# A change to a kernel

A Trainium2 kernel in raw Bass for eight cores. Each change is traced through the code before it is run; then its result is given, and at the end why.

## The inputs

From the reference program:

~~~python
kernel_name = 'mk_recurrent_d1_jaxref_1024_746985'
def setup_inputs(seed: int = 0):
    np.random.seed(seed)
    _w = jnp.asarray
    def _L0_attn_setup():
        import jax, jax.numpy as jnp
        import numpy as np
        N, B, C = (288, 64, 1024)
        H = 16
        P_PER_TASK = 4
        NUM_TASKS = 7
        def _prompt_mask(n, p, num_tasks, dtype):
            P = (num_tasks + 1) * p
            r = jnp.arange(n)[:, None]
            c = jnp.arange(n)[None, :]
            blocked = (c < P) & ~((r < P) & (r >= c // p * p))
            return jnp.where(blocked, -jnp.inf, 0.0).astype(dtype)
        key = jax.random.key(seed)
        k1, k2, k3 = jax.random.split(key, 3)
        x = jax.random.normal(k1, (N, B, C), dtype=jnp.float32)
        Wqkv = jax.random.normal(k2, (3 * C, C), dtype=jnp.float32) * 0.02
        bqkv = jnp.zeros((3 * C,), dtype=jnp.float32)
        Wproj = jax.random.normal(k3, (C, C), dtype=jnp.float32) * 0.02
        bproj = jnp.zeros((C,), dtype=jnp.float32)
        return {'x': x, 'Wqkv': Wqkv, 'bqkv': bqkv, 'Wproj': Wproj, 'bproj': bproj}
    _L0_attn_in = _L0_attn_setup()
    def _L0_ffn_setup():
        import jax, jax.numpy as jnp
        import numpy as np
        B, S, D_IN, D_OUT, N_COMP = (4, 2048, 1024, 1024, 8)
        key = jax.random.key(seed)
        kx, ksw, kcw = jax.random.split(key, 3)
        sel_lim = (6.0 / (D_IN + D_OUT * N_COMP)) ** 0.5
        comp_lim = (6.0 / (D_OUT + D_IN)) ** 0.5
        return {'x': jax.random.normal(kx, (B, S, D_IN), dtype=jnp.float32), 'sel_w': jax.random.uniform(ksw, (D_OUT * N_COMP, D_IN), minval=-sel_lim, maxval=sel_lim, dtype=jnp.float32), 'sel_b': jnp.zeros((D_OUT * N_COMP,), dtype=jnp.float32), 'comp_w': jax.random.uniform(kcw, (N_COMP, D_OUT, D_IN), minval=-comp_lim, maxval=comp_lim, dtype=jnp.float32), 'comp_b': jnp.zeros((N_COMP, D_OUT), dtype=jnp.float32)}
    _L0_ffn_in = _L0_ffn_setup()
    _d = {
        "L0_attn_x": _L0_attn_in["x"],
        "L0_attn_Wqkv": _L0_attn_in["Wqkv"],
        "L0_attn_bqkv": _L0_attn_in["bqkv"],
        "L0_attn_Wproj": _L0_attn_in["Wproj"],
        "L0_attn_bproj": _L0_attn_in["bproj"],
        "L0_ffn_sel_w": _L0_ffn_in["sel_w"],
        "L0_ffn_sel_b": _L0_ffn_in["sel_b"],
        "L0_ffn_comp_w": _L0_ffn_in["comp_w"],
        "L0_ffn_comp_b": _L0_ffn_in["comp_b"],
    }
    _x0 = _d["L0_attn_x"]
    _d["L0_attn_x"] = jax.random.normal(jax.random.fold_in(jax.random.key(seed), 1), (4, 4096, 1024), dtype=_x0.dtype)
    del _x0
    return _d
~~~

## The kernel

This version passes the check below.

~~~python
import numpy as np
from contextlib import ExitStack
import concourse.bass as bass
import concourse.mybir as mybir
from concourse.bass_utils import run_bass_kernel_spmd
F32 = mybir.dt.float32
BF16 = mybir.dt.bfloat16
U16 = mybir.dt.uint16
AF = mybir.ActivationFunctionType
ALU = mybir.AluOpType
AX = mybir.AxisListType
NCORES = 8
NSEQ = 4
IBC = 512
NT = 16
CM = 1024
KC = 8
NC = 8
HD = 64
SCALE = float(HD) ** -0.5
NCOMP = 8
NXT = 7
NRING = 8
NQKV = 96
NH = 128
NPIECE = 24 + 2 * 64
def half_of(h):
    return h // 16, (h // 2) % 8, h % 2
def cmp_steps(h):
    oc, w, half = half_of(h)
    return oc * 14 + (w - 1) * 2 + half + 1
def av_half(p):
    return 3 + p * 120 // 128
def av_pieces(h):
    return [p for p in range(128) if av_half(p) == h]
def gate_at(h):
    g = h - 18
    if g < 0 or g % 16 > 1:
        return None
    return g // 16, g % 16
def qkv_unit(c, comp, tb):
    if c < 2:
        return tb * 6 + c * 3 + comp
    return 24 + (c - 2) * 12 + comp * 4 + tb
def build_program():
    nc = bass.Bass("TRN2", target_bir_lowering=False)
    x_h = nc.dram_tensor("x", [NSEQ, IBC, CM], F32, kind="ExternalInput").ap()
    w_h = nc.dram_tensor("w", [NPIECE, 128, 1024], F32, kind="ExternalInput").ap()
    wp_h = nc.dram_tensor("wp", [KC, 128, 1024], F32, kind="ExternalInput").ap()
    bt_h = nc.dram_tensor("btab", [128, 152], F32, kind="ExternalInput").ap()
    bp_h = nc.dram_tensor("brow", [1, 1024], F32, kind="ExternalInput").ap()
    out_h = nc.dram_tensor("out", [NSEQ, IBC, CM], F32, kind="ExternalOutput").ap()
    es0 = ExitStack()
    es_q = ExitStack()
    es_g = ExitStack()
    es_x = ExitStack()
    es_s = ExitStack()
    es_r = ExitStack()
    def sb(es, name, shape, dt):
        return es.enter_context(nc.sbuf_tensor(name, shape, dt))
    xnT = sb(es0, "xnT", [128, KC, 2048], BF16)
    ring = sb(es0, "ring", [128, NRING, KC, 128], BF16)
    Mx = sb(es0, "Mx", [128, 2, 1024], F32)
    Fs = sb(es0, "Fs", [128, 2, 2, 1024], BF16)
    Cb = sb(es0, "Cb", [128, 2, 1024], BF16)
    mask = sb(es0, "mask", [128, 2, 1024], U16)
    Aw = sb(es0, "Aw", [128, 1024], BF16)
    smd = sb(es0, "smd", [128, 1024], F32)
    smm = sb(es0, "smm", [128, 256], F32)
    smz = sb(es0, "smz", [128, 256], F32)
    smr = sb(es0, "smr", [128, 256], F32)
    abuf = sb(es0, "abuf", [128, 2, 2048], BF16)
    P2 = sb(es0, "P2", [128, 2048], BF16)
    T1 = sb(es0, "T1", [128, 1024], F32)
    ident = sb(es0, "ident", [128, 128], BF16)
    Zr = sb(es0, "Zr", [128, 254], BF16)
    ones = sb(es0, "ones", [128, 128], BF16)
    bt = sb(es0, "bt", [128, 152], F32)
    hml = sb(es0, "hml", [128, 1024], BF16)
    eps_t = sb(es0, "eps_t", [128, 1], F32)
    bn6 = sb(es0, "bn6", [128, 2, 12], F32)
    mv = sb(es0, "mv", [128, NT, 2], F32)
    std = sb(es0, "std", [128, NT], F32)
    rstd = sb(es0, "rstd", [128, NT], F32)
    nmr = sb(es0, "nmr", [128, NT], F32)
    vA = sb(es0, "vA", [128, NC + 1, 2048], BF16)
    vT = vA[:, 1:NC + 1, :]
    attnT = vA[:, 0:NC, :]
    qk = sb(es_q, "qk", [128, 3, 2, 2048], BF16)
    prod = sb(es_q, "prod", [128, 2, 2048], BF16)
    es_q.close()
    Fg = sb(es_g, "Fg", [128, NT, CM], BF16)
    xt = sb(es_x, "xt", [128, NXT, CM], F32)
    xnb = sb(es_x, "xnb", [128, 2, CM], BF16)
    es_x.close()
    wpb = sb(es_s, "wpb", [128, KC, 1024], BF16)
    sel = sb(es_r, "sel", [128, 64, 128], BF16)
    es_r.close()
    xre = sb(es_s, "xre", [128, 4, CM], F32)
    es_s.close()
    es_g.close()
    outs = abuf[:].rearrange("p a f -> p (a f)").bitcast(F32).rearrange("p (a f) -> p a f", a=2)
    bp_row = smd[0:1, :]
    bp_rest = T1[0:1, :]
    bp_hml = P2[0:1, :].rearrange("p (a f) -> p a f", a=2)
    bp_lo = Cb[0:1, 0, :]
    slot = [es0.enter_context(nc.psum_tensor(f"slot{i}", [128, 1024], F32)) for i in range(3)]
    aux = es0.enter_context(nc.psum_tensor("aux", [128, 1024], F32))
    def qkv_bank(u):
        return slot[(u % 6) // 2][:, (u % 2) * 512:(u % 2) * 512 + 512]
    def aux_bank(i):
        return aux[:, (i % 2) * 512:(i % 2) * 512 + 512]
    def sem(name):
        return es0.enter_context(nc.semaphore(name))
    const_ok = sem("const_ok")
    sel_ok = sem("sel_ok")
    bt_in = sem("bt_in")
    bp_in = sem("bp_in")
    bp_ok = sem("bp_ok")
    hml_in = sem("hml_in")
    x_in = [sem(f"x_in{i}") for i in range(NXT)]
    stat_ok = sem("stat_ok")
    var_ok = sem("var_ok")
    std_ok = sem("std_ok")
    rsq_ok = sem("rsq_ok")
    rs_ok = sem("rs_ok")
    xn_ok = sem("xn_ok")
    tr_pe = sem("tr_pe")
    tr_out = sem("tr_out")
    w_in = [sem(f"w_in{i}") for i in range(NRING)]
    qkv_pe = sem("qkv_pe")
    qkv_out = sem("qkv_out")
    prod_ok = sem("prod_ok")
    sc_pe = sem("sc_pe")
    sm_step = sem("sm_step")
    dif_ok = sem("dif_ok")
    exp_ok = sem("exp_ok")
    a_ok = sem("a_ok")
    s_pe = sem("s_pe")
    c_pe = sem("c_pe")
    s0_out = sem("s0_out")
    c_out = sem("c_out")
    mask_ok = sem("mask_ok")
    max_ok = sem("max_ok")
    cp_ok = sem("cp_ok")
    aux_pe = sem("aux_pe")
    aux_out = sem("aux_out")
    p2_ok = sem("p2_ok")
    t1_ok = sem("t1_ok")
    av_ok = sem("av_ok")
    wp_in = sem("wp_in")
    xr_in = [sem(f"xr_in{i}") for i in range(4)]
    proj_pe = sem("proj_pe")
    gate_ok = sem("gate_ok")
    out_ok = sem("out_ok")
    o_done = [sem("o_done0"), sem("o_done1")]
    def rows_of(t):
        return t // 4, slice((t % 4) * 128, (t % 4) * 128 + 128)
    def sync_program(e):
        for t in range(NT):
            nn, rows = rows_of(t)
            if t >= NXT:
                e.wait_ge(xn_ok, t - NXT + 1)
            e.dma_start(out=xt[:, t % NXT, :], in_=x_h[nn, rows, :]).then_inc(x_in[t % NXT], 16)
            if t == 3:
                e.dma_start(out=bt[:], in_=bt_h).then_inc(bt_in, 16)
                e.dma_start(out=bp_row, in_=bp_h).then_inc(bp_in, 16)
        e.wait_ge(bp_ok, 5)
        e.dma_start(out=hml[0:2, :], in_=bp_hml).then_inc(hml_in, 16)
        e.dma_start(out=hml[2:3, :], in_=bp_lo).then_inc(hml_in, 16)
        e.wait_ge(av_ok, 32)
        for t in range(NT):
            nn, rows = rows_of(t)
            if t >= 4:
                e.wait_ge(out_ok, t - 3)
            e.dma_start(out=xre[:, t % 4, :], in_=x_h[nn, rows, :]).then_inc(xr_in[t % 4], 16)
            if t >= 2:
                store_rows(e, t - 2)
        store_rows(e, NT - 2)
        store_rows(e, NT - 1)
        e.wait_ge(o_done[0], 16 * (NT // 2))
        e.wait_ge(o_done[1], 16 * (NT // 2))
    def store_rows(e, t):
        nn, rows = rows_of(t)
        e.wait_ge(out_ok, t + 1)
        e.dma_start(out=out_h[nn, rows, :], in_=outs[:, t % 2, :]).then_inc(o_done[t % 2], 16)
    def tensor_program(e):
        def weight(i):
            return ring[:, i % NRING]
        def weight_wait(i):
            e.wait_ge(w_in[i % NRING], 16 * (i // NRING + 1))
        def tile_transposes(t):
            e.wait_ge(xn_ok, t + 1)
            if t >= 2:
                e.wait_ge(tr_out, t - 1)
            bank = aux_bank(t).bitcast(BF16)
            for k in range(KC):
                tr = e.transpose(bank[:, k * 128:(k + 1) * 128], xnb[:, t % 2, k * 128:(k + 1) * 128], ident[:])
            tr.then_inc(tr_pe, 1)
        def qkv_matmuls(c, comp, tb):
            u, i = qkv_unit(c, comp, tb), c * 3 + comp
            if u >= 6:
                e.wait_ge(qkv_out, u - 5)
            for k in range(KC):
                mm = e.matmul(qkv_bank(u), weight(i)[:, k, :], xnT[:, k, tb * 512:(tb + 1) * 512],
                              start=(k == 0), stop=(k == KC - 1))
            mm.then_inc(qkv_pe, 1)
        def score_matmuls(j):
            c, n = j // 4, j % 4
            e.wait_ge(prod_ok, j + 1)
            pj = prod[:, j % 2, :].rearrange("p (m b) -> p m b", m=NSEQ)
            for bh in range(2):
                i = bh * 32 + n * 8 + c
                for mp in range(2):
                    mm = e.matmul(aux_bank(mp), Zr[:, 126 - 2 * i:254 - 2 * i],
                                  pj[:, 2 * mp:2 * mp + 2, bh * 256:bh * 256 + 256],
                                  start=(j == 0 and bh == 0), stop=(j == 31 and bh == 1))
            mm.then_inc(sc_pe, 1)
        def ffn_wait(s, h):
            if s == 0:
                e.wait_ge(qkv_out, NQKV)
            if s == 0 and h >= 2:
                e.wait_ge(c_out, h - 1)
            if s == 1 and h >= 1:
                oc, w, half = half_of(h - 1)
                if w == 0:
                    e.wait_ge(s0_out, oc * 2 + half + 1)
                else:
                    e.wait_ge(max_ok, cmp_steps(h - 1))
        def ffn_matmuls(s, h):
            oc, w, half = half_of(h)
            i = 24 + 2 * (oc * 8 + w) + s
            if half == 0:
                weight_wait(i)
            ffn_wait(s, h)
            ps = slot[(2 * h + s) % 3]
            for q in range(2):
                tok = half * 1024 + q * 512
                for k in range(KC):
                    mm = e.matmul(ps[:, q * 512:(q + 1) * 512], weight(i)[:, k, :], xnT[:, k, tok:tok + 512],
                                  start=(k == 0), stop=(k == KC - 1))
            mm.then_inc((s_pe, c_pe)[s], 1)
        def broadcast_matmul(a, p):
            j, mp, bh = p // 4, (p // 2) % 2, p % 2
            c, n = j // 4, j % 4
            i = bh * 32 + n * 8 + c
            if p == 0:
                e.wait_ge(a_ok, 1)
                e.wait_ge(sel_ok, 2)
            if a >= 2:
                e.wait_ge(aux_out, a - 1)
            e.matmul(aux_bank(a), sel[:, i, :], Aw[:, mp * 512:(mp + 1) * 512], start=True, stop=True).then_inc(aux_pe, 1)
        def gate_transposes(a, oc, half):
            e.wait_ge(cp_ok, oc * 14 + 12 + half + 1)
            e.wait_ge(aux_out, a - 1)
            bank = aux_bank(a).bitcast(BF16)
            for k in range(8):
                tr = e.transpose(bank[:, k * 128:(k + 1) * 128], Fs[:, oc % 2, half, k * 128:(k + 1) * 128], ident[:])
            tr.then_inc(aux_pe, 1)
        def proj_matmuls(t):
            s = 256 + t
            ps = slot[s % 3]
            if t == 0:
                e.wait_ge(c_out, NH - 1)
                e.wait_ge(wp_in, 16 * KC)
                e.wait_ge(av_ok, 32)
                e.wait_ge(hml_in, 32)
            elif t == 1:
                e.wait_ge(max_ok, cmp_steps(NH - 1))
            elif t == 2:
                e.wait_ge(c_out, NH)
            else:
                e.wait_ge(gate_ok, t - 2)
            for q in range(2):
                for k in range(KC):
                    e.matmul(ps[:, q * 512:(q + 1) * 512], attnT[:, k, t * 128:(t + 1) * 128],
                             wpb[:, k, q * 512:(q + 1) * 512], start=(k == 0), stop=False)
                mm = e.matmul(ps[:, q * 512:(q + 1) * 512], ones[:], hml[:, q * 512:(q + 1) * 512],
                              start=False, stop=True)
            mm.then_inc(proj_pe, 1)
        e.wait_ge(const_ok, 8)
        for t in range(4):
            tile_transposes(t)
        for tb in range(4):
            e.wait_ge(tr_out, 4 * tb + 4)
            for i in range(6):
                if tb == 0:
                    weight_wait(i)
                qkv_matmuls(i // 3, i % 3, tb)
                if tb < 3 and i in (1, 2, 4, 5):
                    tile_transposes(4 * tb + 4 + (1, 2, 4, 5).index(i))
        for c in range(2, NC):
            for comp in range(3):
                weight_wait(c * 3 + comp)
                for tb in range(4):
                    qkv_matmuls(c, comp, tb)
                    at = comp * 4 + tb
                    if c == 2 and at % 3 == 2:
                        score_matmuls(2 * (at // 3))
                        score_matmuls(2 * (at // 3) + 1)
                    elif at % 3 == 2:
                        score_matmuls((c - 1) * 4 + at // 3)
        a = 0
        for h in range(NH):
            for s in range(2):
                ffn_matmuls(s, h)
                if h == 0:
                    score_matmuls(28 + 2 * s)
                    score_matmuls(29 + 2 * s)
            for p in av_pieces(h):
                broadcast_matmul(a, p)
                a += 1
            if gate_at(h):
                gate_transposes(a, *gate_at(h))
                a += 1
        proj_matmuls(0)
        gate_transposes(a, 7, 0)
        proj_matmuls(1)
        gate_transposes(a + 1, 7, 1)
        for t in range(2, NT):
            proj_matmuls(t)
    def scalar_program(e):
        def square_root(t):
            e.wait_ge(var_ok, t + 1)
            e.activation(std[:, t:t + 1], mv[:, t, 1:2], AF.Sqrt, bias=eps_t[:]).then_inc(std_ok, 1)
        def normalize(t):
            e.wait_ge(rs_ok, t + 1)
            if t >= 2:
                e.wait_ge(tr_pe, t - 1)
            e.activation(xnb[:, t % 2, :], xt[:, t % NXT, :], AF.Identity, scale=rstd[:, t:t + 1],
                         bias=nmr[:, t:t + 1]).then_inc(xn_ok, 1)
        def qkv_evict(c, comp, tb):
            u = qkv_unit(c, comp, tb)
            e.wait_ge(qkv_pe, u + 1)
            if comp < 2 and c >= 3:
                e.wait_ge(prod_ok, (c - 2) * 4)
            dst = vT[:, c, tb * 512:(tb + 1) * 512] if comp == 2 else qk[:, c % 3, comp, tb * 512:(tb + 1) * 512]
            e.activation(dst, qkv_bank(u), AF.Identity, bias=bt[:, c * 3 + comp:c * 3 + comp + 1]).then_inc(qkv_out, 1)
        def ffn_evict(h):
            oc, w, half = half_of(h)
            if w == 0:
                e.wait_ge(s_pe, h + 1)
                if oc:
                    e.wait_ge(max_ok, cmp_steps(h - 2))
                col = 24 + oc * 8
                e.activation(Mx[:, half, :], slot[(2 * h) % 3][:], AF.Identity,
                             bias=bt[:, col:col + 1]).then_inc(s0_out, 1)
                if oc >= 2:
                    e.wait_ge(aux_pe, gate_aux[(oc - 2) * 2 + half] + 1)
                dst = Fs[:, oc % 2, half, :]
            else:
                if cmp_steps(h) > 2:
                    e.wait_ge(cp_ok, cmp_steps(h) - 2)
                dst = Cb[:, cmp_steps(h) % 2, :]
            e.wait_ge(c_pe, h + 1)
            col = 88 + oc * 8 + w
            e.activation(dst, slot[(2 * h + 1) % 3][:], AF.Identity, bias=bt[:, col:col + 1]).then_inc(c_out, 1)
        def broadcast_evict(a, p):
            j, mp, bh = p // 4, (p // 2) % 2, p % 2
            if j >= 2:
                e.wait_ge(p2_ok, j - 1)
            e.wait_ge(aux_pe, a + 1)
            dst = abuf[:, j % 2, :].rearrange("p (m b) -> p m b", m=NSEQ)
            e.copy(out=dst[:, 2 * mp:2 * mp + 2, bh * 256:bh * 256 + 256],
                   in_=aux_bank(a).rearrange("p (m b) -> p m b", m=2)).then_inc(aux_out, 1)
        def gate_evict(a, oc, half):
            e.wait_ge(aux_pe, a + 1)
            e.activation(Fg[:, half * 8:half * 8 + 8, oc * 128:(oc + 1) * 128],
                         aux_bank(a).bitcast(BF16).rearrange("p (t o) -> p t o", t=8),
                         AF.Silu).then_inc(aux_out, 1)
        gate_aux = []
        n = 0
        for h in range(NH):
            n += len(av_pieces(h))
            if gate_at(h):
                gate_aux.append(n)
                n += 1
        e.wait_ge(const_ok, 8)
        square_root(0)
        for t in range(4):
            square_root(t + 1)
            normalize(t)
        e.wait_ge(bt_in, 16)
        for tb in range(4):
            for i in range(6):
                if tb < 3 and i in (0, 1, 3, 4):
                    t = 4 * tb + 4 + (0, 1, 3, 4).index(i)
                    if t + 1 < NT:
                        square_root(t + 1)
                    normalize(t)
                qkv_evict(i // 3, i % 3, tb)
        for c in range(2, NC):
            for comp in range(3):
                for tb in range(4):
                    qkv_evict(c, comp, tb)
        e.wait_ge(hml_in, 32)
        a = 0
        for h in range(NH):
            ffn_evict(h)
            if h == 1:
                e.wait_ge(dif_ok, 1)
                e.activation(smd[:], smd[:], AF.Exp, scale=SCALE).then_inc(exp_ok, 1)
            for p in av_pieces(h):
                broadcast_evict(a, p)
                a += 1
            if gate_at(h):
                gate_evict(a, *gate_at(h))
                a += 1
        gate_evict(a, 7, 0)
        gate_evict(a + 1, 7, 1)
    def vector_program(e):
        def statistics(t):
            b = bn6[:, t % 2, :]
            e.wait_ge(x_in[t % NXT], 16 * (t // NXT + 1))
            if t >= 2:
                e.wait_ge(var_ok, t - 1)
            e.bn_stats(b[:, 0:6], xt[:, t % NXT, 0:512]).then_inc(stat_ok, 1)
            e.bn_stats(b[:, 6:12], xt[:, t % NXT, 512:1024]).then_inc(stat_ok, 1)
            e.wait_ge(stat_ok, 2 * t + 2)
            e.bn_aggr(mv[:, t, :], b).then_inc(var_ok, 1)
        def inverse_root(t):
            e.wait_ge(std_ok, t + 1)
            e.reciprocal(rstd[:, t:t + 1], std[:, t:t + 1]).then_inc(rsq_ok, 1)
            e.wait_ge(rsq_ok, t + 1)
            e.scalar_tensor_tensor(out=nmr[:, t:t + 1], in0=mv[:, t, 0:1], scalar=-1.0, in1=rstd[:, t:t + 1],
                                   op0=ALU.mult, op1=ALU.mult).then_inc(rs_ok, 1)
        def tile_evict(t):
            e.wait_ge(tr_pe, t + 1)
            e.tensor_copy(out=xnT[:, :, t * 128:(t + 1) * 128],
                          in_=aux_bank(t).bitcast(BF16).rearrange("p (k b) -> p k b", k=KC)).then_inc(tr_out, 1)
        def products(j):
            c, n = j // 4, j % 4
            e.wait_ge(qkv_out, qkv_unit(c, 1, 3) + 1)
            if j >= 2:
                e.wait_ge(sc_pe, j - 1)
            q_n = qk[:, c % 3, 0, n * 512:(n + 1) * 512].unsqueeze(1).broadcast_to((128, NSEQ, 512))
            e.tensor_tensor(out=prod[:, j % 2, :].rearrange("p (m b) -> p m b", m=NSEQ),
                            in0=qk[:, c % 3, 1, :].rearrange("p (m b) -> p m b", m=NSEQ),
                            in1=q_n, op=ALU.mult).then_inc(prod_ok, 1)
        def softmax_head():
            e.wait_ge(sc_pe, 32)
            e.tensor_reduce(out=smm[:], in_=aux[:].rearrange("p (m b) -> p b m", m=NSEQ), axis=AX.X,
                            op=ALU.max).then_inc(sm_step, 1)
            e.wait_ge(sm_step, 1)
            e.wait_ge(hml_in, 32)
            e.tensor_tensor(out=smd[:].rearrange("p (m b) -> p m b", m=NSEQ),
                            in0=aux[:].rearrange("p (m b) -> p m b", m=NSEQ),
                            in1=smm[:].unsqueeze(1).broadcast_to((128, NSEQ, 256)),
                            op=ALU.subtract).then_inc(dif_ok, 1)
        def softmax_tail():
            e.wait_ge(exp_ok, 1)
            e.tensor_reduce(out=smz[:], in_=smd[:].rearrange("p (m b) -> p b m", m=NSEQ), axis=AX.X,
                            op=ALU.add).then_inc(sm_step, 1)
            e.wait_ge(sm_step, 2)
            e.reciprocal(smr[:], smz[:]).then_inc(sm_step, 1)
            e.wait_ge(sm_step, 3)
            e.tensor_tensor(out=Aw[:].rearrange("p (m b) -> p m b", m=NSEQ),
                            in0=smd[:].rearrange("p (m b) -> p m b", m=NSEQ),
                            in1=smr[:].unsqueeze(1).broadcast_to((128, NSEQ, 256)),
                            op=ALU.mult).then_inc(a_ok, 1)
        def compare(h):
            oc, w, half = half_of(h)
            n = cmp_steps(h)
            ps = slot[(2 * h) % 3]
            col = 24 + oc * 8 + w
            e.wait_ge(s_pe, h + 1)
            if w == 1:
                e.wait_ge(s0_out, oc * 2 + half + 1)
            else:
                e.wait_ge(max_ok, n - 2)
            if n > 2:
                e.wait_ge(cp_ok, n - 2)
            e.scalar_tensor_tensor(out=mask[:, n % 2, :], in0=ps[:], scalar=bt[:, col:col + 1], in1=Mx[:, half, :],
                                   op0=ALU.add, op1=ALU.is_gt).then_inc(mask_ok, 1)
            e.wait_ge(mask_ok, n)
            e.scalar_tensor_tensor(out=Mx[:, half, :], in0=ps[:], scalar=bt[:, col:col + 1], in1=Mx[:, half, :],
                                   op0=ALU.add, op1=ALU.max).then_inc(max_ok, 1)
        def choose(h):
            oc, w, half = half_of(h)
            n = cmp_steps(h)
            e.wait_ge(c_out, h + 1)
            e.wait_ge(mask_ok, n)
            if n > 2:
                e.wait_ge(cp_ok, n - 2)
            e.copy_predicated(out=Fs[:, oc % 2, half, :], mask=mask[:, n % 2, :],
                              data=Cb[:, n % 2, :]).then_inc(cp_ok, 1)
        def weigh_values(j, a_end):
            c, n = j // 4, j % 4
            e.wait_ge(aux_out, a_end)
            if j:
                e.wait_ge(t1_ok, j)
            e.tensor_tensor(out=P2[:], in0=abuf[:, j % 2, :], in1=vT[:, c, :], op=ALU.mult).then_inc(p2_ok, 1)
            e.wait_ge(p2_ok, j + 1)
            if j:
                e.wait_ge(av_ok, j)
            e.tensor_tensor(out=T1[:], in0=P2[:, 0:1024], in1=P2[:, 1024:2048], op=ALU.add).then_inc(t1_ok, 1)
            e.wait_ge(t1_ok, j + 1)
            e.tensor_tensor(out=attnT[:, c, n * 512:(n + 1) * 512], in0=T1[:, 0:512], in1=T1[:, 512:1024],
                            op=ALU.add).then_inc(av_ok, 1)
        def epilogue(t):
            if t >= 2:
                e.wait_ge(o_done[t % 2], 16 * (t // 2))
            e.wait_ge(proj_pe, t + 1)
            e.tensor_tensor(out=outs[:, t % 2, :], in0=Fg[:, t, :], in1=slot[(256 + t) % 3][:],
                            op=ALU.mult).then_inc(gate_ok, 1)
            e.wait_ge(gate_ok, t + 1)
            e.wait_ge(xr_in[t % 4], 16 * (t // 4 + 1))
            e.tensor_tensor(out=outs[:, t % 2, :], in0=outs[:, t % 2, :], in1=xre[:, t % 4, :],
                            op=ALU.add).then_inc(out_ok, 1)
        for step in range(NT + 3):
            if step < NT:
                statistics(step)
            if 1 <= step <= NT:
                inverse_root(step - 1)
            if step >= 3:
                tile_evict(step - 3)
        e.wait_ge(bt_in, 16)
        for j in range(32):
            products(j)
        softmax_head()
        softmax_tail()
        a = 0
        for h in range(NH):
            oc, w, half = half_of(h)
            if w:
                compare(h)
            for p in av_pieces(h - 1):
                a += 1
                if p % 4 == 3:
                    weigh_values(p // 4, a)
            if h and gate_at(h - 1):
                a += 1
            if w:
                choose(h)
        e.wait_ge(aux_out, 128 + 16)
        for t in range(NT):
            epilogue(t)
    def gpsimd_program(e):
        e.memset(eps_t[:], 1e-5).then_inc(const_ok, 1)
        e.memset(ones[:], 1.0).then_inc(const_ok, 1)
        e.memset(hml[:], 0.0).then_inc(const_ok, 1)
        e.memset(ident[:], 0.0).then_inc(const_ok, 1)
        e.memset(Zr[:], 0.0).then_inc(const_ok, 1)
        e.wait_ge(const_ok, 5)
        e.affine_select(out=ident[:], in_=ident[:], compare_op=ALU.not_equal, fill=1.0, base=0,
                        pattern=[[-1, 128]], channel_multiplier=1).then_inc(const_ok, 1)
        e.wait_ge(const_ok, 6)
        e.memset(Zr[0:64, 126:127], 1.0).then_inc(const_ok, 1)
        e.wait_ge(const_ok, 7)
        e.memset(Zr[64:128, 127:128], 1.0).then_inc(const_ok, 1)
        e.wait_ge(x_in[2], 16)
        for i in range(NPIECE):
            if i == NRING:
                split_bias(e)
            if i == 16:
                e.wait_ge(xn_ok, NT)
                e.memset(sel[:], 0.0).then_inc(sel_ok, 1)
                e.wait_ge(sel_ok, 1)
                e.affine_select(out=sel[:].rearrange("p i (a d) -> p (i a) d", a=2),
                                in_=sel[:].rearrange("p i (a d) -> p (i a) d", a=2),
                                compare_op=ALU.not_equal, fill=1.0, base=0,
                                pattern=[[-1, 128], [0, 64]], channel_multiplier=1).then_inc(sel_ok, 1)
            if i >= NRING:
                j = i - NRING
                if j < 24:
                    e.wait_ge(qkv_pe, qkv_unit(j // 3, j % 3, 3) + 1)
                else:
                    e.wait_ge((s_pe, c_pe)[j % 2], 2 * ((j - 24) // 2) + 2)
            e.dma_start(out=ring[:, i % NRING].rearrange("p k o -> p (k o)"),
                        in_=w_h[i]).then_inc(w_in[i % NRING], 16)
        e.wait_ge(av_ok, 16)
        for k in range(KC):
            e.dma_start(out=wpb[:, k, :], in_=wp_h[k]).then_inc(wp_in, 16)
    def split_bias(e):
        e.wait_ge(bp_in, 16)
        e.tensor_copy(out=bp_hml[:, 0, :], in_=bp_row).then_inc(bp_ok, 1)
        e.wait_ge(bp_ok, 1)
        e.tensor_tensor(out=bp_rest, in0=bp_row, in1=bp_hml[:, 0, :], op=ALU.subtract).then_inc(bp_ok, 1)
        e.wait_ge(bp_ok, 2)
        e.tensor_copy(out=bp_hml[:, 1, :], in_=bp_rest).then_inc(bp_ok, 1)
        e.wait_ge(bp_ok, 3)
        e.tensor_tensor(out=bp_row, in0=bp_rest, in1=bp_hml[:, 1, :], op=ALU.subtract).then_inc(bp_ok, 1)
        e.wait_ge(bp_ok, 4)
        e.tensor_copy(out=bp_lo, in_=bp_row).then_inc(bp_ok, 1)
    with nc.Block() as block:
        block.sync(sync_program)
        block.tensor(tensor_program)
        block.scalar(scalar_program)
        block.vector(vector_program)
        block.gpsimd(gpsimd_program)
    es0.close()
    return nc
def _prep_inputs(L0_attn_x, L0_attn_Wqkv, L0_attn_bqkv, L0_attn_Wproj,
                 L0_attn_bproj, L0_ffn_sel_w, L0_ffn_sel_b, L0_ffn_comp_w,
                 L0_ffn_comp_b):
    f32 = np.float32
    def stationary(rows):
        return rows.T.reshape(KC, 128, 128).transpose(1, 0, 2).reshape(128, 1024)
    wqkv = np.asarray(L0_attn_Wqkv, dtype=f32).reshape(3, NC, 128, CM)
    sel = np.asarray(L0_ffn_sel_w, dtype=f32).reshape(NC, 128, NCOMP, CM)
    cmp_ = np.asarray(L0_ffn_comp_w, dtype=f32).reshape(NCOMP, NC, 128, CM)
    w = [stationary(wqkv[comp, c]) for c in range(NC) for comp in range(3)]
    for oc in range(NC):
        for n in range(NCOMP):
            w.append(stationary(sel[oc, :, n]))
            w.append(stationary(cmp_[n, oc]))
    w = np.ascontiguousarray(np.stack(w))
    wp = np.ascontiguousarray(np.asarray(L0_attn_Wproj, dtype=f32).T.reshape(KC, 128, CM))
    bqkv = np.asarray(L0_attn_bqkv, dtype=f32).reshape(3, NC, 128).transpose(2, 1, 0).reshape(128, 24)
    bsel = np.asarray(L0_ffn_sel_b, dtype=f32).reshape(NC, 128, NCOMP).transpose(1, 0, 2).reshape(128, 64)
    bcmp = np.asarray(L0_ffn_comp_b, dtype=f32).reshape(NCOMP, NC, 128).transpose(2, 1, 0).reshape(128, 64)
    bt = np.ascontiguousarray(np.concatenate([bqkv, bsel, bcmp], axis=1))
    bp = np.ascontiguousarray(np.asarray(L0_attn_bproj, dtype=f32)[None, :])
    x = np.asarray(L0_attn_x, dtype=f32)
    in_maps = []
    for c in range(NCORES):
        in_maps.append(dict(x=np.ascontiguousarray(x[:, c * IBC:(c + 1) * IBC, :]), w=w, wp=wp, btab=bt, brow=bp))
    return in_maps
def kernel(**inputs):
    in_maps = _prep_inputs(**inputs)
    nc = build_program()
    res = run_bass_kernel_spmd(nc, in_maps, core_ids=list(range(NCORES)))
    return np.concatenate([r["out"] for r in res.results], axis=1)
~~~

## The check

Each version is built for the chip and then run in the instruction-level simulator with its race detector on. The run must end, and the outputs must be finite and agree with the reference within bounds. A version can fail by a data race, a semaphore race, a deadlock, NaN or inf, wrong values, a read of memory that it has not written, or a refusal by the build. The simulator fills memory that was never written with NaN and refuses most reads of bytes that still belong to an earlier tile. The race detector takes semaphore waits and drains, with what follows from them, as order. Queue order serves between TensorE's matmuls and transposes, except in the row-tile case below; on another engine it does not order a compute instruction's write after an earlier compute instruction's read, whatever the distance. It also counts as data races, when nothing orders them, two engines on one PSUM bank and 32-partition quadrant, reads included; two matmuls from different row tiles of one tiling mode into one bank and quadrant; and two Pool instructions in which different Q7 cores both read or both write the same 16 partitions, the cores being counted from each operand's start partition. A wait on an engine's compute instruction covers its earlier compute instructions. Most reads of SBUF or PSUM bytes last written under another tensor's name are refused, padding included.

## Change 1, to the kernel above

~~~diff
--- before.py
+++ after.py
@@ -20,7 +20,8 @@
 SCALE = float(HD) ** -0.5
 NCOMP = 8
 NXT = 7
-NRING = 8
+NRING = 6
+NSTAGE = 2
 NQKV = 96
 NH = 128
 NPIECE = 24 + 2 * 64
@@ -51,6 +52,7 @@
     bp_h = nc.dram_tensor("brow", [1, 1024], F32, kind="ExternalInput").ap()
     out_h = nc.dram_tensor("out", [NSEQ, IBC, CM], F32, kind="ExternalOutput").ap()
     es0 = ExitStack()
+    es_m = ExitStack()
     es_q = ExitStack()
     es_g = ExitStack()
     es_x = ExitStack()
@@ -59,16 +61,13 @@
     def sb(es, name, shape, dt):
         return es.enter_context(nc.sbuf_tensor(name, shape, dt))
     xnT = sb(es0, "xnT", [128, KC, 2048], BF16)
+    stage = sb(es0, "stage", [128, NSTAGE, CM], F32)
     ring = sb(es0, "ring", [128, NRING, KC, 128], BF16)
     Mx = sb(es0, "Mx", [128, 2, 1024], F32)
     Fs = sb(es0, "Fs", [128, 2, 2, 1024], BF16)
     Cb = sb(es0, "Cb", [128, 2, 1024], BF16)
     mask = sb(es0, "mask", [128, 2, 1024], U16)
     Aw = sb(es0, "Aw", [128, 1024], BF16)
-    smd = sb(es0, "smd", [128, 1024], F32)
-    smm = sb(es0, "smm", [128, 256], F32)
-    smz = sb(es0, "smz", [128, 256], F32)
-    smr = sb(es0, "smr", [128, 256], F32)
     abuf = sb(es0, "abuf", [128, 2, 2048], BF16)
     P2 = sb(es0, "P2", [128, 2048], BF16)
     T1 = sb(es0, "T1", [128, 1024], F32)
@@ -89,6 +88,11 @@
     qk = sb(es_q, "qk", [128, 3, 2, 2048], BF16)
     prod = sb(es_q, "prod", [128, 2, 2048], BF16)
     es_q.close()
+    smd = sb(es_m, "smd", [128, 1024], F32)
+    smm = sb(es_m, "smm", [128, 256], F32)
+    smz = sb(es_m, "smz", [128, 256], F32)
+    smr = sb(es_m, "smr", [128, 256], F32)
+    es_m.close()
     Fg = sb(es_g, "Fg", [128, NT, CM], BF16)
     xt = sb(es_x, "xt", [128, NXT, CM], F32)
     xnb = sb(es_x, "xnb", [128, 2, CM], BF16)
@@ -100,7 +104,7 @@
     es_s.close()
     es_g.close()
     outs = abuf[:].rearrange("p a f -> p (a f)").bitcast(F32).rearrange("p (a f) -> p a f", a=2)
-    bp_row = smd[0:1, :]
+    bp_row = Mx[0:1, 0, :]
     bp_rest = T1[0:1, :]
     bp_hml = P2[0:1, :].rearrange("p (a f) -> p a f", a=2)
     bp_lo = Cb[0:1, 0, :]
@@ -127,7 +131,8 @@
     xn_ok = sem("xn_ok")
     tr_pe = sem("tr_pe")
     tr_out = sem("tr_out")
-    w_in = [sem(f"w_in{i}") for i in range(NRING)]
+    w_in = [sem(f"w_in{i}") for i in range(NSTAGE)]
+    cast_ok = sem("cast_ok")
     qkv_pe = sem("qkv_pe")
     qkv_out = sem("qkv_out")
     prod_ok = sem("prod_ok")
@@ -157,17 +162,28 @@
     def rows_of(t):
         return t // 4, slice((t % 4) * 128, (t % 4) * 128 + 128)
     def sync_program(e):
+        def load_piece(i):
+            if i >= NSTAGE:
+                e.wait_ge(cast_ok, i - NSTAGE + 1)
+            e.dma_start(out=stage[:, i % NSTAGE, :], in_=w_h[i]).then_inc(w_in[i % NSTAGE], 16)
         for t in range(NT):
             nn, rows = rows_of(t)
             if t >= NXT:
                 e.wait_ge(xn_ok, t - NXT + 1)
             e.dma_start(out=xt[:, t % NXT, :], in_=x_h[nn, rows, :]).then_inc(x_in[t % NXT], 16)
+            if t == 3 or t == 6:
+                load_piece(t // 3 * 2 - 2)
+                load_piece(t // 3 * 2 - 1)
+            if t == 7 or t == 8:
+                load_piece(t - 3)
             if t == 3:
                 e.dma_start(out=bt[:], in_=bt_h).then_inc(bt_in, 16)
                 e.dma_start(out=bp_row, in_=bp_h).then_inc(bp_in, 16)
         e.wait_ge(bp_ok, 5)
         e.dma_start(out=hml[0:2, :], in_=bp_hml).then_inc(hml_in, 16)
         e.dma_start(out=hml[2:3, :], in_=bp_lo).then_inc(hml_in, 16)
+        for i in range(6, NPIECE):
+            load_piece(i)
         e.wait_ge(av_ok, 32)
         for t in range(NT):
             nn, rows = rows_of(t)
@@ -188,7 +204,7 @@
         def weight(i):
             return ring[:, i % NRING]
         def weight_wait(i):
-            e.wait_ge(w_in[i % NRING], 16 * (i // NRING + 1))
+            e.wait_ge(cast_ok, i + 1)
         def tile_transposes(t):
             e.wait_ge(xn_ok, t + 1)
             if t >= 2:
@@ -336,6 +352,15 @@
                 e.wait_ge(prod_ok, (c - 2) * 4)
             dst = vT[:, c, tb * 512:(tb + 1) * 512] if comp == 2 else qk[:, c % 3, comp, tb * 512:(tb + 1) * 512]
             e.activation(dst, qkv_bank(u), AF.Identity, bias=bt[:, c * 3 + comp:c * 3 + comp + 1]).then_inc(qkv_out, 1)
+        def cast_piece(i):
+            e.wait_ge(w_in[i % NSTAGE], 16 * (i // NSTAGE + 1))
+            j = i - NRING
+            if 0 <= j < 24:
+                e.wait_ge(qkv_pe, qkv_unit(j // 3, j % 3, 3) + 1)
+            elif j >= 24:
+                e.wait_ge((s_pe, c_pe)[j % 2], 2 * ((j - 24) // 2) + 2)
+            e.copy(out=ring[:, i % NRING].rearrange("p k o -> p (k o)"),
+                   in_=stage[:, i % NSTAGE, :]).then_inc(cast_ok, 1)
         def ffn_evict(h):
             oc, w, half = half_of(h)
             if w == 0:
@@ -381,8 +406,14 @@
             square_root(t + 1)
             normalize(t)
         e.wait_ge(bt_in, 16)
+        cast_piece(0)
+        cast_piece(1)
         for tb in range(4):
             for i in range(6):
+                if tb == 0 and i < 4:
+                    cast_piece(i + 2)
+                if tb == 3 and 2 <= i < 5:
+                    cast_piece(i + 4)
                 if tb < 3 and i in (0, 1, 3, 4):
                     t = 4 * tb + 4 + (0, 1, 3, 4).index(i)
                     if t + 1 < NT:
@@ -391,11 +422,16 @@
                 qkv_evict(i // 3, i % 3, tb)
         for c in range(2, NC):
             for comp in range(3):
+                cast_piece(c * 3 + comp + 3)
+                if c == NC - 1 and comp == 2:
+                    cast_piece(c * 3 + comp + 4)
                 for tb in range(4):
                     qkv_evict(c, comp, tb)
         e.wait_ge(hml_in, 32)
         a = 0
         for h in range(NH):
+            if h + 28 < NPIECE:
+                cast_piece(h + 28)
             ffn_evict(h)
             if h == 1:
                 e.wait_ge(dif_ok, 1)
@@ -548,26 +584,14 @@
         e.memset(Zr[0:64, 126:127], 1.0).then_inc(const_ok, 1)
         e.wait_ge(const_ok, 7)
         e.memset(Zr[64:128, 127:128], 1.0).then_inc(const_ok, 1)
-        e.wait_ge(x_in[2], 16)
-        for i in range(NPIECE):
-            if i == NRING:
-                split_bias(e)
-            if i == 16:
-                e.wait_ge(xn_ok, NT)
-                e.memset(sel[:], 0.0).then_inc(sel_ok, 1)
-                e.wait_ge(sel_ok, 1)
-                e.affine_select(out=sel[:].rearrange("p i (a d) -> p (i a) d", a=2),
-                                in_=sel[:].rearrange("p i (a d) -> p (i a) d", a=2),
-                                compare_op=ALU.not_equal, fill=1.0, base=0,
-                                pattern=[[-1, 128], [0, 64]], channel_multiplier=1).then_inc(sel_ok, 1)
-            if i >= NRING:
-                j = i - NRING
-                if j < 24:
-                    e.wait_ge(qkv_pe, qkv_unit(j // 3, j % 3, 3) + 1)
-                else:
-                    e.wait_ge((s_pe, c_pe)[j % 2], 2 * ((j - 24) // 2) + 2)
-            e.dma_start(out=ring[:, i % NRING].rearrange("p k o -> p (k o)"),
-                        in_=w_h[i]).then_inc(w_in[i % NRING], 16)
+        split_bias(e)
+        e.wait_ge(tr_pe, NT)
+        e.memset(sel[:], 0.0).then_inc(sel_ok, 1)
+        e.wait_ge(sel_ok, 1)
+        e.affine_select(out=sel[:].rearrange("p i (a d) -> p (i a) d", a=2),
+                        in_=sel[:].rearrange("p i (a d) -> p (i a) d", a=2),
+                        compare_op=ALU.not_equal, fill=1.0, base=0,
+                        pattern=[[-1, 128], [0, 64]], channel_multiplier=1).then_inc(sel_ok, 1)
         e.wait_ge(av_ok, 16)
         for k in range(KC):
             e.dma_start(out=wpb[:, k, :], in_=wp_h[k]).then_inc(wp_in, 16)
~~~

### Trace

1. Hunks in order.
- `NRING` 8→6, `NSTAGE = 2`: ring slots and every `% NRING`.
- `es_m`: a new stack. `stage` F32 [128, 2, 1024] is added; `smd`, `smm`, `smz`, `smr` leave the permanent stack and are allocated after `es_q.close()` and freed before `Fg`.
- `bp_row` moves from `smd` to `Mx[0:1, 0, :]`.
- `w_in` becomes two semaphores; `cast_ok` is new.
- Sync: `load_piece` at t = 3, 6, 7, 8, then 6..151 after the `hml` DMAs.
- Tensor: `weight_wait` waits `cast_ok`.
- Scalar: `cast_piece` stage→ring, at five places.
- GpSimd: the weight loop and the `x_in[2]` wait go; `split_bias` runs straight after the constants; the `sel` wait becomes `tr_pe` NT.

2. Space. `stage` adds 8192 B, the ring loses 2×2048 B, and the softmax buffers (4096 + 3×1024 = 7168 B) leave the permanent part. The net is −3072 B there. The later stacks start at the same relative place with unchanged sizes, and 7168 B is below `Fg`'s 32768 B. The peak falls.

3. Aliases of the softmax buffers. They start where `qk` starts: `smd` covers `qk[:,0,0,:]`, the other three lie in `qk[:,0,1,:]`. `qk` slot 0 serves c = 0, 3, 6. Could `smm` be written while a product of c = 6 still reads? `softmax_head` does `e.wait_ge(sc_pe, 32)`; the score matmuls of j = 31 waited `prod_ok` 32, so all products have finished. The ScalarE writes of `qk` were covered by the products' `qkv_out` waits. `prod` starts 24576 B in, so it is untouched.

4. The other side: `Fg` tiles 0 to 3 overlie these bytes. The first `gate_evict` is at h = 18 and waits `aux_pe`. TensorE's first broadcast waited `a_ok` 1, whose increment comes from the last reader of `smd` and `smr`. Earlier VectorE readers (`smm`, `smz`) are chained by `sm_step` and `dif_ok`, and ScalarE's Exp by `exp_ok`. Each buffer is written under its own name before it is read. `Fg` is wholly written (8 oc × 2 halves) before the epilogue's `aux_out` 144. That covers the name rule too.

5. `bp_row` in `Mx`. Writers: the sync DMA, then Pool's subtract (`bp_ok` 4). Last reader: the copy to `bp_lo` (`bp_ok` 5). Sync waits 5, then the two DMAs raise `hml_in` to 32. ScalarE's first write of `Mx` is `ffn_evict(0)`, after `e.wait_ge(hml_in, 32)`. VectorE touches `Mx` only after `s0_out`. `T1` and `P2` are written by VectorE after `softmax_head`'s `hml_in` wait, which stays. `Cb` has ScalarE's own wait.

6. Pool neighbours. `memset(Zr[64:128, ...])` is now followed directly by `split_bias`, on partition 0. The memset writes partitions 64–127 and the copies write partition 0, so no group of 16 is shared. The `Zr[0:64]` write was waited for with `const_ok` 7. `sel`'s memset would meet partitions 64–127 with other cores, but it waits `tr_pe` 16, and TensorE began with `const_ok` 8: ordered. `split_bias` writes against `sel`'s memset: both use core 0 for partition 0.

7. `sel` region. It overlies `xt` slots 4–6 and `xnb`. Is `tr_pe` 16 enough without `xn_ok`? The sixteenth transposes wait `xn_ok` 16, and each `normalize` waited `rs_ok`, which follows that tile's statistics, which waited its load. All readers of `xt` and `xnb` are done. `wpb` overlies `xt` 0–3, and its DMAs come after that same wait plus `av_ok` 16. The removed `x_in[2]` wait protected no bytes.

8. Stage slots. `load_piece(i)` waits `cast_ok` i−1, meaning casts 0..i−2 have finished, including the slot's last reader. Load i−2 had landed before that cast, so one DMA at a time uses each `w_in`; the Trainium skill's DMA page wants one semaphore per in-flight slot, and this gives it. Cast 7 waits `w_in[1]` ≥ 64: loads 1, 3, 5, 7.

9. Ring slots. Cast i overwrites piece i−6. For j < 24 the wait is the tb = 3 unit of j: j = 0 gives 19, j = 5 gives 24, j = 6 (c = 2) gives 28. For j ≥ 24: j = 24 gives `s_pe` 2, j = 25 gives `c_pe` 2, j = 145 gives `c_pe` 122, each the second half's matmul. TensorE reads come after `cast_ok` i+1. Casts run 0,1 / 2..5 / 6,7,8 / 9..26, 27 / 28..151, in order without a gap, so the count names the piece.

10. Deadlock at the start. Sync issues x0..x3, loads 0, 1, then `bt`, `brow`, x4, x5, x6, then load 2 waiting `cast_ok` 1. ScalarE needs `var_ok` 5 (x4) and `rs_ok` 4 before its first cast; both are available, as VectorE's steps up to 4 need only `tr_pe` 2. Casts 0, 1 release loads 2, 3. At tb = 0:
- i = 0: cast 2, `square_root(5)` (x5), `normalize(4)` (`tr_pe` 3). TensorE's `tr_out` 4 needs step 6, hence x6 and `std_ok` 6, both there.
- i = 1: cast 3, whose load needed `cast_ok` 2.
- i = 2: cast 4; its load follows x7 (`xn_ok` 1) and needs `cast_ok` 3, given at i = 0.
- i = 3: cast 5; load 5 needs `xn_ok` 2 and `cast_ok` 4. `square_root(7)` needs x7, issued before load 4.
- i = 4: `square_root(8)` needs x8, issued before load 5.

x9..x15 wait only `xn_ok` 3..9. No cycle.

11. tb = 3. Cast 6 at i = 2 needs `qkv_pe` 19; unit 18 was evicted at i = 0. Load 6 needs `bp_ok` 5 (Pool depends only on `bp_in`) and `cast_ok` 5. Casts 7 and 8 need units 19 and 20; unit 20 waits `qkv_out` 15, long past. TensorE's piece 6 needs cast 6.

12. Middle. At (c, comp) cast 3c+comp+3 frees piece 3c+comp−3, already evicted by ScalarE, while TensorE needs piece 3c+comp, cast earlier. At c = 7, comp = 2: cast 26 needs `qkv_pe` 84, cast 27 needs 88, both evicted.

13. FFN. At h, cast h+28 needs at most h completions: h = 2 needs `s_pe` 2, h = 3 needs `c_pe` 2; `ffn_evict(h−1)` already waited `c_pe` h. TensorE at h needs at most piece h+25, cast at h−3. The last cast, 151, is at h = 123; h = 126 uses 150 and 151. Sync leaves its load loop after `cast_ok` 150, before `av_ok` 32 is due, and nothing earlier needs its xre loads.

14. Operand legality. The cast is a ScalarE copy, SBUF F32 [128, 1024] to SBUF BF16 [128, 1024], with the keyword form used in `broadcast_evict`. The stage loads are F32 to F32, as a sync DMA requires, since casts need GpSimd. `wpb` loads stay on GpSimd. The weights are rounded to BF16 once, as before.

15. Forecast. Nothing found remains open. The riskiest new access is the softmax scratch laid over `qk` and `Fg`: `e.wait_ge(sc_pe, 32)` closes its front and the `a_ok` wait before the first broadcast closes its back. Next is ScalarE waiting for TensorE in `cast_piece`, closed because every such count belongs to units already evicted or just issued. The version should pass.

Verdict before the run: it passes the check (chance of passing: 92 in 100).

### Result

The version passed the check. It also gave the right result on a Trainium2 chip.

## Why change 1 passed

A near version failed with a data race:

~~~text
RaceCondition: Single-core race (core 0)
WRITE(sel) without proper synchronization with prior op READ(xnb) which is PE instruction #249, but this WRITE is only synchronized with PE instructions through #240.
Prior Instruction I-740 :  PE Matmult out=[dt.bfloat16@aux_set:[[2048, 128], [1, 128]]] in=[dt.bfloat16@ident_set:[[128, 128], [1, 128]], dt.bfloat16@xnb_set:[[2048, 128], [1, 128]]] start_tensor_calc=True stop_tensor_calc=True is_transpose=True tile_size=(128, 128) tile_position=(0, 0) 
Current Instruction I-10364 :  PL Memset out=[dt.bfloat16@sel_set:[[8192, 128], [1, 8192]]] mode=Const constant=0  update:S[sel_ok]++1
~~~

From that version to this one:

~~~diff
--- before.py
+++ after.py
@@ -586,5 +586,5 @@
         e.memset(Zr[64:128, 127:128], 1.0).then_inc(const_ok, 1)
         split_bias(e)
-        e.wait_ge(xn_ok, NT)
+        e.wait_ge(tr_pe, NT)
         e.memset(sel[:], 0.0).then_inc(sel_ok, 1)
         e.wait_ge(sel_ok, 1)
~~~

`sel` takes the bytes of `xt` slots 4 to 6 and of `xnb`, so Pool's `e.memset(sel[:], 0.0)` must follow the last transpose that reads `xnb`. In the passing kernel the loop's `qkv_pe` waits gave this: pieces 8 to 15 waited for counts from 19 up to 32, and TensorE issues every transpose that reads `xnb` before unit 18. The change removes that loop from GpSimd, so the line before the memset has to carry the order alone.

The near version kept `e.wait_ge(xn_ok, NT)`. That count says ScalarE has written tile 15's `xnb`, not that TensorE has read it. Before `normalize(15)`, ScalarE had waited only for `tr_pe` 14 and, in `qkv_evict` of unit 15, for `qkv_pe` 16.

Counting matmuls and transposes from 1, unit 15 ends at #240 and tile 14's first transpose is #249, which fits the message's two numbers; the tile is likely, the pair `sel`/`xnb` is named. `e.wait_ge(tr_pe, NT)` waits for the sixteenth tile's last transpose, and by the check's rule a wait on an engine's compute instruction covers its earlier compute instructions. Each tile's transposes waited `xn_ok`, so ScalarE's reads of `xt` are covered too.

The trace in hindsight. The forecast was right. Step 7 decided it: it put `sel` over `xt` slots 4–6 and `xnb`, asked whether `tr_pe` 16 suffices without `xn_ok`, and closed that through the sixteenth transposes. Step 15 ranked the softmax scratch as the riskiest access instead; no run shows a failure there. Recounted, the numbers hold: −3072 B; `qkv_pe` 19, 24, 28, 84, 88; `c_pe` 122; last cast at h = 123. The passing run settles the start-up order of steps 10 and 11 and the casts' waits of steps 9, 12 and 13 in the simulator; the chip gave the right result in its own run.

To carry over. When a loop of DMA waits moves off an engine, check each remaining write there that reuses another buffer's bytes: it must be ordered after that buffer's last reader, here by `tr_pe`, not only after its writer, `xn_ok`.
